# A change to a kernel

A Trainium2 kernel in raw Bass. Each change is traced through the code before it is run; then its result is given, and at the end why.

## The inputs

From the reference program:

~~~python
kernel_name = 'mk_prb_d1_jaxref_r8_05ca56'
~~~

The reference program's inputs, by name, type and shape:

~~~text
L0_attn_x: float32 [16, 256, 128]
L0_attn_conv_w: float32 [128, 1, 4]
L0_attn_conv_b: float32 [128]
L0_attn_W_r: float32 [128, 128]
L0_attn_b_r: float32 [128]
L0_attn_W_i: float32 [128, 128]
L0_attn_b_i: float32 [128]
L0_attn_log_a: float32 [128]
L0_attn_W_out: float32 [128, 128]
L0_attn_gamma: float32 [128]
L0_ffn_Wr: float32 [128, 8]
L0_ffn_W1: float32 [8, 128, 512]
L0_ffn_W2: float32 [8, 512, 128]
~~~

## The kernel

This version passes the check below. Parts that the changes do not touch are left out, as marked.

~~~python
from contextlib import ExitStack
import concourse.bass as bass
from concourse import mybir
F32 = mybir.dt.float32
I32 = mybir.dt.int32
F16 = mybir.dt.float16
BF16 = mybir.dt.bfloat16
ALU = mybir.AluOpType
ACT = mybir.ActivationFunctionType
AX_X = mybir.AxisListType.X
P = 128
B, L, D = 16, 256, 128
T = B * L
E, F = 8, 512
CAP = T // E
C = 4
J = T // C // P
NT = C * J
TC = T // C
SC = TC // L
HC = TC // 2
KF = F // P
ST = CAP // P
NS = E * ST
TAPS = 4
Q = P // C
NB = TC // Q
PARTS = 3
PART_STEP = 2.0 ** 11
LN_EPS = 1e-5
RMS_EPS = 1e-6
LOGA_FLOOR = -20.0
WR_T, WI_T, WO_T = 0, D, 2 * D
ROUTER = 3 * D
CONV_W = ROUTER + E
CONV_B, BIAS_R, BIAS_I, LOG_A = (CONV_W + TAPS + i for i in range(4))
NPAR = LOG_A + 1
def rglru_moe_kernel(nc, x, params, gamma, w1, w2, xn_rows, out):
    x_rows = x.rearrange("b l d -> (b l) d")
    out_rows = out.rearrange("b l d -> (b l) d")
    def chunk_rows(dram, c):
        return dram[c * TC:(c + 1) * TC, :].rearrange("(p j) d -> p (j d)", p=P)
    with ExitStack() as ctx:
        def sb(name, shape, dt=F32):
            return ctx.enter_context(nc.sbuf_tensor(name, shape, dt))
        def psum(name):
            return ctx.enter_context(nc.psum_tensor(name, [P, 512], F32))
        def sem(name):
            return ctx.enter_context(nc.semaphore(name))
        par = sb("par", [P, NPAR])
        gam = sb("gam", [P, D])
        w1_sb = sb("w1_sb", [P, E * F])
        w2_sb = sb("w2_sb", [P, E * KF * D])
        x_tok = sb("x_tok", [P, NT * D])
        xn_tok = sb("xn_tok", [P, NT * D])
        xnT = sb("xnT", [P, T])
        xc = sb("xc", [P, T])
        dec = sb("dec", [P, T])
        inp = sb("inp", [P, T])
        sca = sb("sca", [P, T])
        h_sb = sb("h_sb", [P, 2, KF * CAP])
        xgT = sb("xgT", [P, 2, CAP])
        ident = sb("ident", [P, P])
        same_q = sb("same_q", [P, P], BF16)
        below = sb("below", [P, P], BF16)
        earlier_q = sb("earlier_q", [P, P], BF16)
        ones = sb("ones", [P, P], BF16)
        diag = sb("diag", [P, TAPS, P])
        iota_tok = sb("iota_tok", [P, NB])
        chunk_of = sb("chunk_of", [P, 1])
        tok_id = sb("tok_id", [P, NB], F16)
        ecap = sb("ecap", [P, E])
        emask = sb("emask", [P, NB, E])
        bmask = sb("bmask", [P, E, NB])
        eps = sb("eps", [P, 3])
        quarter = eps[:, 2:3]
        stats = sb("stats", [P, NT, 6])
        mv = sb("mv", [P, NT, 2])
# ... lines 79 to 101 left out
        lo_i = sb("lo_i", [P, NB], I32)
        lo16 = sb("lo16", [P, NB], F16)
        hi16 = sb("hi16", [P, NB], F16)
        hi_eq = sb("hi_eq", [P, NS, NB], F16)
        hi_val = sb("hi_val", [P, NS, NB], F16)
        prob = sb("prob", [P, NB])
        part = sb("part", [P, PARTS, NB], F16)
        rest = sb("rest", [P, PARTS, NB])
        idx = sb("idx", [P, NS], I32)
        p_slot = sb("p_slot", [P, NS])
        p_sum = sb("p_sum", [P, NS])
        sq = sb("sq", [P, D])
        ssq = sb("ssq", [P, NT])
        rms = sb("rms", [P, NT])
        yT = sb("yT", [P, CAP])
        lgT = h_sb[:, 0, 0:C * NB * E]
        low_eq = h_sb[:, 1, :].bitcast(F16).rearrange("p (v b) -> p v b", b=NB)
        hi_part = xn_tok[:, 0:NB * PARTS * NS // 2].bitcast(F16).rearrange("p (k s b) -> p k s b", k=PARTS, s=NS)
        values = inp[:, 2 * TC:4 * TC].bitcast(F16).rearrange("p (v b) -> p v b", b=NB)
        hs = xnT
        gathered = x_tok
        attn = xn_tok
        tp = [psum("tp0"), psum("tp1")]
        gate = [psum("gate0"), psum("gate1")]
        hid = [psum("hid0"), psum("hid1")]
        two = ctx.enter_context(nc.psum_tensor("two", [P, 2 * HC], F32))
        yb, tb = two[:, 0:HC], two[:, HC:2 * HC]
        in_block = yb[:, 0:E * NB]
        before = tb[:, 0:E * NB]
        totals = tb[:, E * NB:E * NB + E]
        table = yb[:, 0:NS]
        p_table = yb[:, NS:NS + PARTS * NS]
        obank = gate
        x_in = [sem(f"x_in{c}") for c in range(C)]
        par_in = sem("par_in")
        gam_in = sem("gam_in")
        w1_in = sem("w1_in")
        w2_in = sem("w2_in")
        x_out = sem("x_out")
        xn_out = sem("xn_out")
        consts = sem("consts")
        fill = sem("fill")
        stat_done = sem("stat_done")
        aggr_done = sem("aggr_done")
        std_done = sem("std_done")
        rstd_done = sem("rstd_done")
        norm_done = sem("norm_done")
# ... lines 149 to 171 left out
        hi_part_done = sem("hi_part_done")
        p_table_done = sem("p_table_done")
        p_slot_done = sem("p_slot_done")
        yT_mm = sem("yT_mm")
        yT_done = sem("yT_done")
        coef = sem("coef")
# ... lines 178 to 187 left out
        decay_done = sem("decay_done")
        square_done = sem("square_done")
        clip_done = sem("clip_done")
        scale_done = sem("scale_done")
        gated_done = sem("gated_done")
        input_done = sem("input_done")
# ... lines 194 to 200 left out
        xg_tp = sem("xg_tp")
        xg_done = sem("xg_done")
        h_mm = sem("h_mm")
        h_done = sem("h_done")
        y_mm = sem("y_mm")
        y_done = sem("y_done")
# ... lines 207 to 209 left out
        DVE_TILES = [(0,)] * (C - 1) + [(0, 1, 4, 5)]
        ACT_TILES = [(1, 4, 5)] * (C - 1) + [(2, 6)]
        POOL_TILES = [(2, 3, 6, 7)] * (C - 1) + [(3, 7)]
        def normalised(eng, c, half):
            for done, tiles in ((norm_done, DVE_TILES), (norm_act, ACT_TILES), (norm_pool, POOL_TILES)):
                eng.wait_ge(done, sum(len(js) for js in tiles[:c]) + sum(j < 4 * (half + 1) for j in tiles[c]))
        BEFORE_ATTN = 5
        @block.sync
        def _(sp):
            for c in range(C):
                sp.dma_start(x_tok[:, c * J * D:(c + 1) * J * D], chunk_rows(x_rows, c)).then_inc(x_in[c], 16)
            for c in range(C):
                normalised(sp, c, 1)
                sp.dma_start(chunk_rows(xn_rows, c), xn_tok[:, c * J * D:(c + 1) * J * D]).then_inc(xn_out, 16)
                sp.wait_ge(x_in[c], 16)
                sp.dma_start(chunk_rows(out_rows, c), x_tok[:, c * J * D:(c + 1) * J * D]).then_inc(x_out, 16)
            sp.dma_start(w1_sb[:, :], w1).then_inc(w1_in, 16)
            sp.dma_start(w2_sb[:, :], w2).then_inc(w2_in, 16)
        EARLY_CONSTS = 3 + 1 + 4
        CONSTS = EARLY_CONSTS + 3
        POOL_CONV, PE_CONV = 2, 2
        GATE_ORDER = (0, 2, 1, 3)
        def gate_count(c):
            return 4 * GATE_ORDER.index(c)
        def convolved(eng, c, half):
            if c < POOL_CONV:
                eng.wait_ge(conv_pool, (TAPS - 1) * (c + 1))
            elif 2 * c < 2 * POOL_CONV + PE_CONV:
                eng.wait_ge(conv_done, 2 * (c - POOL_CONV) + half + 1)
            else:
                eng.wait_ge(conv_dve, c - POOL_CONV - PE_CONV // 2 + 1)
        GATES_AFTER = {0: (3,)}
        DECAY_AT = {0: (0, 1), 1: (2, 3)}
        SCALE_AT = {2: (0, 1), 3: (2, 3)}
        PROJECT_AT = {3: (1,), 4: (4,), 5: (6,)}
        PROJECT_AFTER = {2: (0,), 3: (2, 3), 4: (5,), 5: (7,)}
        @block.gpsimd
        def _(pool):
            g = nc.gpsimd
            g.memset(eps[:, 0:1], LN_EPS).then_inc(consts, 1)
            g.memset(eps[:, 1:2], RMS_EPS).then_inc(consts, 1)
            g.memset(eps[:, 2:3], 0.25).then_inc(consts, 1)
            exact = dict(allow_small_or_imprecise_dtypes=True)
            in_q = [[-Q, C], [0, Q]]
            g.memset(ident[:, :], 0.0).then_inc(fill, 1)
# ... lines 255 to 260 left out
            def normalise(c):
                pool.wait_ge(nmr_done, c + 1)
                for j in POOL_TILES[c]:
                    t = c * J + j
                    g.tensor_scalar(xn_tok[:, t * D:(t + 1) * D], x_tok[:, t * D:(t + 1) * D], rstd[:, t:t + 1],
                                    nmr[:, t:t + 1], ALU.mult, ALU.add).then_inc(norm_pool, 1)
            pool.wait_ge(fill, 4)
            g.memset(emask[:, :, 0:1], 0.0).then_inc(consts, 1)
            g.memset(bmask[:, :, 0:1], 0.0).then_inc(consts, 1)
            g.iota(ecap[:, :], [[CAP, E]], base=0, channel_multiplier=0, **exact).then_inc(consts, 1)
            g.iota(iota_tok[:, :], [[Q, NB]], base=-T // 2, channel_multiplier=1, **exact).then_inc(consts, 1)
            g.iota(values, [[1, P], [0, NB]], base=0, channel_multiplier=0, **exact).then_inc(valued, 1)
# ... lines 273 to 287 left out
            added = [0]
            def conv(c):
                dst = xc[:, c * TC:(c + 1) * TC].rearrange("d (s l) -> d s l", l=L)
                for back in range(1, TAPS):
                    src = sca[:, back * TC:(back + 1) * TC].rearrange("d (s l) -> d s l", l=L)
                    pool.wait_ge(tap_done, TAPS * c + back + 1)
                    if back > 1:
                        pool.wait_ge(conv_pool, added[0])
                    added[0] += 1
                    g.tensor_tensor(dst[:, :, back:], dst[:, :, back:], src[:, :, 0:L - back],
                                    ALU.add).then_inc(conv_pool, 1)
            normalise(3)
            for c in range(POOL_CONV):
                conv(c)
            def gather(e):
                for s in range(e * ST, (e + 1) * ST):
                    g.indirect_dma_start(gathered[:, s * D:(s + 1) * D], None, xn_rows,
                                         bass.IndirectOffsetOnAxis(ap=idx[:, s:s + 1], axis=0)
                                         ).then_inc(gather_in[e], 16)
            def scatter(e):
                pool.wait_ge(y_done, e + 1)
                for s in range(e * ST, (e + 1) * ST):
                    g.indirect_dma_start(out_rows, bass.IndirectOffsetOnAxis(ap=idx[:, s:s + 1], axis=0),
                                         gathered[:, s * D:(s + 1) * D], None,
                                         compute_op=ALU.add).then_inc(scattered, 16)
# ... lines 313 to 332 left out
        def _(pe):
            mm = nc.tensor.matmul
            pe.wait_ge(consts, 4)
            def router(n):
                c, half = n // 2, n % 2
                if n == 0:
                    pe.wait_ge(par_in, 16)
                    pe.wait_ge(psum_clear, 1)
                pe.wait_ge(xnT_done, 2 * (c + 1))
                return mm(two[c * Q:c * Q + E, half * HC:(half + 1) * HC], par[:, ROUTER:ROUTER + E],
                          xnT[:, c * TC + half * HC:c * TC + (half + 1) * HC], start=True, stop=True)
            for n in range(2 * C):
# ... lines 345 to 347 left out
                for i in range(4):
                    t = 4 * n + i
                    last = nc.tensor.transpose(tp[n % 2][:, i * P:(i + 1) * P],
                                               xn_tok[:, t * D:(t + 1) * D], ident[:, :])
                last.then_inc(tp_done, 1)
                if n % 2 == 1 and n > 1:
                    router(n - 3)
                    router(n - 2)
            router(2 * C - 2)
            router(2 * C - 1).then_inc(logits_done, 1)
            def conv(i):
                n = 2 * POOL_CONV + i
                if i == 0:
                    pe.wait_ge(diag_done, TAPS)
                elif i >= 2:
                    pe.wait_ge(conv_done, i - 1)
                cols = slice(n * HC, (n + 1) * HC)
                src = xnT[:, cols].rearrange("d (s l) -> d s l", l=L)
                dst = hid[i % 2][:, :].rearrange("d (s l) -> d s l", l=L)
                mm(hid[i % 2][:, :], diag[:, TAPS - 1, :], xnT[:, cols], start=True, stop=False)
                for back in range(1, TAPS):
                    last = mm(dst[:, :, back:], diag[:, TAPS - 1 - back, :], src[:, :, 0:L - back],
                              start=False, stop=(back == TAPS - 1))
                last.then_inc(conv_mm, 1)
            def gate_half(c, i):
                n = gate_count(c) + i
                convolved(pe, c, i % 2)
                if n >= 2:
                    pe.wait_ge(gate_free, n - 1)
                w = WR_T if i < 2 else WI_T
                mm(gate[n % 2][:, :], par[:, w:w + D], xc[:, c * TC + (i % 2) * HC:c * TC + (i % 2 + 1) * HC],
                   start=True, stop=True).then_inc(gate_mm, 1)
            def gates(c):
                for i in range(4):
                    gate_half(c, i)
            conv(0)
            pe.wait_ge(consts, CONSTS)
            pe.wait_ge(onehot_done, 1)
            oh = onehot[:, :, :].rearrange("p e b -> p (e b)")
            mm(in_block, same_q[:, :], oh, start=True, stop=True).then_inc(in_block_done, 1)
            mm(before, below[:, :], oh, start=True, stop=False)
            pe.wait_ge(row_done, 1)
            mm(before, earlier_q[:, :], in_row16[:, :].unsqueeze(2).to_broadcast([P, E, NB]), start=False, stop=True)
            mm(totals, ones[:, :], in_row16[:, :], start=True, stop=True).then_inc(before_done, 1)
            conv(1)
            gates(0)
            pe.wait_ge(hi_done, 1)
            for b in range(NB):
                pe.wait_ge(low_done, b // (NB // 2) + 1)
                last = mm(table, low_eq[:, :, b], hi_val[:, :, b], start=(b == 0), stop=(b == NB - 1))
            last.then_inc(table_done, 1)
            def p_pass():
                pe.wait_ge(hi_part_done, PARTS)
                for b in range(NB):
                    last = mm(p_table, low_eq[:, :, b], hi_part[:, :, :, b],
                              start=(b == 0), stop=(b == NB - 1))
                last.then_inc(p_table_done, 1)
            def turn(e):
                pe.wait_ge(gather_in[e], 16 * ST)
                if e >= 2:
                    pe.wait_ge(xg_done, e - 1)
                for i in range(ST):
                    s = e * ST + i
                    last = nc.tensor.transpose(tp[e % 2][:, i * P:(i + 1) * P],
                                               gathered[:, s * D:(s + 1) * D], ident[:, :])
                last.then_inc(xg_tp, 1)
            def up(e):
                pe.wait_ge(xg_done, e + 1)
                if e == 0:
                    pe.wait_ge(w1_in, 16)
                    pe.wait_ge(conv_done, PE_CONV)
                for k in range(KF):
                    n = e * KF + k
                    if n >= 2:
                        pe.wait_ge(h_done, n - 1)
                    mm(hid[n % 2][:, :], w1_sb[:, e * F + k * P:e * F + (k + 1) * P], xgT[:, e % 2, :],
                       start=True, stop=True).then_inc(h_mm, 1)
            def down(e):
                pe.wait_ge(h_done, KF * (e + 1))
                if e == 0:
                    pe.wait_ge(w2_in, 16)
                    pe.wait_ge(hi_done, 1)
                else:
                    pe.wait_ge(yT_done, e)
                for k in range(KF):
                    last = mm(tb, w2_sb[:, (e * KF + k) * D:(e * KF + k + 1) * D],
                              h_sb[:, e % 2, k * CAP:(k + 1) * CAP], start=(k == 0), stop=(k == KF - 1))
                last.then_inc(yT_mm, 1)
            def back(e):
                pe.wait_ge(yT_done, e + 1)
                if e == 0:
                    pe.wait_ge(p_slot_done, 1)
                else:
                    pe.wait_ge(y_done, e)
                for s in range(ST):
                    last = nc.tensor.transpose(yb[:, s * D:(s + 1) * D], yT[:, s * P:(s + 1) * P], ident[:, :])
                last.then_inc(y_mm, 1)
            def project(n):
                c = n // 2
                pe.wait_ge(scan_done, c + 1)
                if n >= 2:
                    pe.wait_ge(attn_done, 4 * (n - 1))
                else:
                    pe.wait_ge(gate_free, 4 * C)
                for i in range(4):
                    j = 4 * (n % 2) + i
                    last = mm(obank[n % 2][:, i * D:(i + 1) * D], hs[:, c * TC + j:(c + 1) * TC:J],
                              par[:, WO_T:WO_T + D], start=True, stop=True)
                last.then_inc(o_mm, 1)
            gates(2)
            gates(1)
# ... lines 459 to 461 left out
            for e in range(E):
                if e + 1 < E:
                    turn(e + 1)
                down(e)
                for n in PROJECT_AT.get(e, ()):
                    project(n)
                if e + 1 < E:
                    up(e + 1)
                back(e)
                for c in GATES_AFTER.get(e, ()):
                    gates(c)
                for n in PROJECT_AFTER.get(e, ()):
                    project(n)
        @block.scalar
        def _(act):
            a = nc.scalar.activation
            act.dma_start(par[:, :], params).then_inc(par_in, 16)
            act.dma_start(gam[:, :], gamma.partition_broadcast(P)).then_inc(gam_in, 16)
            def root(c):
                if c == 0:
                    act.wait_ge(consts, 3)
                act.wait_ge(aggr_done, J * (c + 1))
                a(std[:, c * J:(c + 1) * J], mv[:, c * J:(c + 1) * J, 1], ACT.Sqrt,
                  bias=eps[:, 0:1]).then_inc(std_done, 1)
            def normalise(c):
                act.wait_ge(nmr_done, c + 1)
                for j in ACT_TILES[c]:
                    t = c * J + j
                    a(xn_tok[:, t * D:(t + 1) * D], x_tok[:, t * D:(t + 1) * D], ACT.Identity,
                      scale=rstd[:, t:t + 1], bias=nmr[:, t:t + 1]).then_inc(norm_act, 1)
            def untile(n):
                c = n // 2
                act.wait_ge(tp_done, n + 1)
                dst = xnT[:, c * TC:(c + 1) * TC].rearrange("d (p j) -> d j p", j=J)
                a(dst[:, 4 * (n % 2):4 * (n % 2) + 4, :], tp[n % 2][:, :].rearrange("d (j p) -> d j p", j=4),
                  ACT.Copy).then_inc(xnT_done, 1)
            def tap(c, back):
                src = xnT[:, c * TC:(c + 1) * TC]
                k = CONV_W + TAPS - 1 - back
                if c == 0 and back == 0:
                    act.wait_ge(par_in, 16)
                if back == 0:
                    act.wait_ge(xnT_done, 2 * (c + 1))
                    ins = a(xc[:, c * TC:(c + 1) * TC], src, ACT.Identity, scale=par[:, k:k + 1],
                            bias=par[:, CONV_B:CONV_B + 1])
                else:
                    if c >= 1:
                        act.wait_ge(conv_pool, (TAPS - 1) * (c - 1) + back)
                    ins = a(sca[:, back * TC:(back + 1) * TC], src, ACT.Identity, scale=par[:, k:k + 1])
                ins.then_inc(tap_done, 1)
            nc.scalar.preload_act_table_set("natural_log_exp_and_others")
            act.wait_ge(coef, 1)
            a(lna[:, 1:2], lna[:, 0:1], ACT.Exp, scale=-1.0).then_inc(lna_act, 1)
            act.wait_ge(coef, 3)
            a(lna[:, 4:5], lna[:, 3:4], ACT.Ln).then_inc(lna_act, 1)
# ... lines 517 to 529 left out
            def biased(i):
                act.wait_ge(conv_mm, i + 1)
                n = 2 * POOL_CONV + i
                a(xc[:, n * HC:(n + 1) * HC], hid[i % 2][:, :], ACT.Identity,
                  bias=par[:, CONV_B:CONV_B + 1]).then_inc(conv_done, 1)
            def gates(c):
                if c == 0:
                    act.wait_ge(coef, 7)
                for i, (dst, bias) in enumerate(((dec, 0), (dec, 0), (inp, 1), (inp, 1))):
                    n = gate_count(c) + i
                    act.wait_ge(gate_mm, n + 1)
                    if c == 2 and i == 2:
                        act.wait_ge(low_done, 2)
                    o = c * TC + (i % 2) * HC
                    a(dst[:, o:o + HC], gate[n % 2][:, :], ACT.Tanh, bias=half_b[:, bias:bias + 1],
                      scale=0.5).then_inc(gate_free, 1)
            def decay(c):
                cols = slice(c * TC, (c + 1) * TC)
                act.wait_ge(gate_free, gate_count(c) + 2)
                a(dec[:, cols], dec[:, cols], ACT.Exp, bias=lna[:, 5:6], scale=lna[:, 5:6]).then_inc(decay_done, 1)
                act.wait_ge(decay_done, c + 1)
                act.wait_ge(conv_pool, (TAPS - 1) * POOL_CONV)
                a(sca[:, cols], dec[:, cols], ACT.Square).then_inc(square_done, 1)
            def relu(e):
                if e == 1:
                    act.wait_ge(p_table_done, 1)
                if e >= 2:
                    act.wait_ge(yT_mm, e - 1)
                for k in range(KF):
                    n = e * KF + k
                    act.wait_ge(h_mm, n + 1)
                    a(h_sb[:, e % 2, k * CAP:(k + 1) * CAP], hid[n % 2][:, :], ACT.Relu).then_inc(h_done, 1)
            def scale(c):
                cols = slice(c * TC, (c + 1) * TC)
                act.wait_ge(clip_done, c + 1)
                a(sca[:, cols], sca[:, cols], ACT.Sqrt, bias=quarter).then_inc(scale_done, 1)
            def squares(n):
                act.wait_ge(o_mm, n + 1)
                for i in range(4):
                    t = 4 * n + i
                    if t >= 1:
                        act.wait_ge(ssq_done, t)
                    a(sq[:, :], obank[n % 2][:, i * D:(i + 1) * D], ACT.Square,
                      accum_out=ssq[:, t:t + 1]).then_inc(ssq_done, 1)
                act.wait_ge(ssq_done, 4 * (n + 1))
                a(rms[:, 4 * n:4 * n + 4], ssq[:, 4 * n:4 * n + 4], ACT.Sqrt, bias=eps[:, 1:2],
                  scale=1.0 / D).then_inc(rms_std, 1)
            def columns(e):
                act.wait_ge(xg_tp, e + 1)
                if e >= 2:
                    act.wait_ge(h_mm, KF * (e - 1))
                a(xgT[:, e % 2, :], tp[e % 2][:, :], ACT.Copy).then_inc(xg_done, 1)
            def output(e):
                act.wait_ge(yT_mm, e + 1)
                if e >= 1:
                    act.wait_ge(y_mm, e)
                a(yT[:, :], tb, ACT.Copy).then_inc(yT_done, 1)
            tap(0, 1)
            tap(0, 2)
            tap(0, 3)
            tap(1, 0)
            tap(1, 1)
            biased(0)
            act.wait_ge(shift_done, 1)
            a(shifted[:, :, :], shifted[:, :, :], ACT.Exp).then_inc(exp_done, 1)
            tap(1, 2)
            biased(1)
            gates(0)
            tap(1, 3)
            gates(2)
            gates(1)
            columns(0)
            relu(0)
            for e in range(E):
                if e + 1 < E:
                    columns(e + 1)
                for c in DECAY_AT.get(e, ()):
                    decay(c)
                for c in SCALE_AT.get(e, ()):
                    scale(c)
                output(e)
                for n in PROJECT_AT.get(e, ()):
                    squares(n)
                if e + 1 < E:
                    relu(e + 1)
                for c in GATES_AFTER.get(e, ()):
                    gates(c)
                for n in PROJECT_AFTER.get(e, ()):
                    squares(n)
        @block.vector
        def _(dve):
            v = nc.vector
            for q in range(C):
                v.memset(chunk_of[q * Q:(q + 1) * Q, :], float((TC - Q) * q)).then_inc(chunked, 1)
            v.memset(two[:, :], 0.0).then_inc(psum_clear, 1)
            log_a = par[:, LOG_A:LOG_A + 1]
            def hold():
                dve.wait_ge(par_in, 16)
                v.tensor_scalar(lna[:, 0:1], log_a, LOGA_FLOOR, None, ALU.max).then_inc(coef, 1)
            def add_one():
                dve.wait_ge(lna_act, 1)
                v.tensor_scalar(lna[:, 2:3], lna[:, 1:2], 1.0, None, ALU.add).then_inc(coef, 1)
            def invert():
                dve.wait_ge(coef, 2)
                v.reciprocal(lna[:, 3:4], lna[:, 2:3]).then_inc(coef, 1)
            coefficient = {3: hold, 5: add_one, 6: invert}
            def moments(c):
                dve.wait_ge(x_in[c], 16)
                for t in range(c * J, (c + 1) * J):
                    v.bn_stats(stats[:, t, :], x_tok[:, t * D:(t + 1) * D]).then_inc(stat_done, 1)
                    if t in coefficient:
                        coefficient[t]()
                for t in range(c * J, (c + 1) * J):
                    dve.wait_ge(stat_done, t + 1)
                    v.bn_aggr(mv[:, t, :], stats[:, t, :]).then_inc(aggr_done, 1)
            def normalise(c):
                dve.wait_ge(std_done, c + 1)
                v.reciprocal(rstd[:, c * J:(c + 1) * J], std[:, c * J:(c + 1) * J]).then_inc(rstd_done, 1)
                dve.wait_ge(rstd_done, c + 1)
                cols = slice(c * J, (c + 1) * J)
                v.scalar_tensor_tensor(nmr[:, cols], mv[:, cols, 0], -1.0, rstd[:, cols], ALU.mult,
                                       ALU.mult).then_inc(nmr_done, 1)
                for j in DVE_TILES[c]:
                    t = c * J + j
                    v.tensor_scalar(xn_tok[:, t * D:(t + 1) * D], x_tok[:, t * D:(t + 1) * D], mv[:, t, 0:1],
                                    rstd[:, t:t + 1], ALU.subtract, ALU.mult).then_inc(norm_done, 1)
            moments(0)
            moments(1)
# ... lines 658 to 664 left out
            for k in range(TAPS):
                v.tensor_scalar(diag[:, k, :], ident[:, :], par[:, CONV_W + k:CONV_W + k + 1], None,
                                ALU.mult).then_inc(diag_done, 1)
            v.tensor_scalar(lna[:, 6:7], log_a, -LOGA_FLOOR, 0.0, ALU.add, ALU.min).then_inc(coef, 1)
            v.tensor_scalar(half_b[:, :], par[:, BIAS_R:BIAS_I + 1], 0.5, None, ALU.mult).then_inc(coef, 1)
            dve.wait_ge(coef, 5)
# ... lines 671 to 677 left out
            def put(ins):
                results[0] += 1
                ins.then_inc(route, 1)
                return results[0]
            def need(n):
                dve.wait_ge(route, n)
            def per_token(ap):
                return ap.unsqueeze(2).to_broadcast([P, NB, E])
            def per_token_eb(ap):
                return ap.unsqueeze(1).to_broadcast([P, E, NB])
            def per_expert(ap):
                return ap.unsqueeze(2).to_broadcast([P, E, NB])
            def over_experts(ap):
                return ap.rearrange("p e b -> p b e")
# ... lines 692 to 695 left out
            equal = put(v.tensor_tensor(eq[:, :, :], lg, per_token(top[:, :]), ALU.is_equal))
            v.tensor_tensor(shifted[:, :, :], lg, per_token(top[:, :]), ALU.subtract).then_inc(shift_done, 1)
            need(equal)
            need(put(v.tensor_tensor_scan(nth[:, :, :].rearrange("p b e -> p (b e)"),
# ... lines 700 to 747 left out
            need(slotted)
            need(put(v.tensor_tensor(slot[:, :], slot[:, :], dslot[:, :], ALU.subtract)))
            need(kept_tok)
            need(put(v.tensor_tensor(slot[:, :], slot[:, :], keep[:, :], ALU.mult)))
# ... lines 752 to 758 left out
            def per_value(ap, n):
                return ap.unsqueeze(1).to_broadcast([P, n, ap.shape[-1]])
# ... lines 761 to 765 left out
            for half in range(2):
                b = slice(half * NB // 2, (half + 1) * NB // 2)
                v.tensor_tensor(low_eq[:, :, b], values[:, :, b], per_value(lo16[:, b], P),
                                ALU.is_equal).then_inc(low_done, 1)
            dve.wait_ge(table_done, 1)
# ... lines 771 to 775 left out
            for k in range(PARTS):
                need(put(v.tensor_copy(part[:, k, :], rest[:, k, :])))
                if k + 1 < PARTS:
                    need(put(v.tensor_tensor(rest[:, k + 1, :], rest[:, k, :], part[:, k, :], ALU.subtract)))
                    need(put(v.tensor_scalar(rest[:, k + 1, :], rest[:, k + 1, :], PART_STEP, None, ALU.mult)))
            taps = [0]
            def conv(c):
                cols = slice(c * TC, (c + 1) * TC)
                src = xnT[:, cols].rearrange("d (s l) -> d s l", l=L)
                dst = xc[:, cols].rearrange("d (s l) -> d s l", l=L)
                v.tensor_scalar(xc[:, cols], xnT[:, cols], par[:, CONV_W + TAPS - 1:CONV_W + TAPS],
                                par[:, CONV_B:CONV_B + 1], ALU.mult, ALU.add).then_inc(conv_tap, 1)
                for back in range(1, TAPS):
                    taps[0] += 1
                    dve.wait_ge(conv_tap, taps[0])
                    k = CONV_W + TAPS - 1 - back
                    v.scalar_tensor_tensor(dst[:, :, back:], src[:, :, 0:L - back], par[:, k:k + 1], dst[:, :, back:],
                                           ALU.mult, ALU.add).then_inc(conv_tap if back < TAPS - 1 else conv_dve, 1)
            def high_parts():
                dve.wait_ge(xn_out, 16 * C)
                for k in range(PARTS):
                    v.tensor_tensor(hi_part[:, k, :, :], hi_eq[:, :, :], per_value(part[:, k, :], NS),
                                    ALU.mult).then_inc(hi_part_done, 1)
            def slot_probabilities():
                dve.wait_ge(p_table_done, 1)
                pt = p_table.rearrange("p (k s) -> p k s", s=NS)
                need(put(v.tensor_copy(p_sum[:, :], pt[:, PARTS - 1, :])))
                for k in range(PARTS - 2, -1, -1):
                    ins = v.scalar_tensor_tensor(p_sum[:, :] if k else p_slot[:, :], p_sum[:, :], 1.0 / PART_STEP,
                                                 pt[:, k, :], ALU.mult, ALU.add)
                    if k:
                        need(put(ins))
                    else:
                        ins.then_inc(p_slot_done, 1)
                dve.wait_ge(p_slot_done, 1)
            def clip(c):
                cols = slice(c * TC, (c + 1) * TC)
                dve.wait_ge(square_done, c + 1)
                v.tensor_scalar(sca[:, cols], sca[:, cols], 1.0, -0.25, ALU.min, ALU.mult).then_inc(clip_done, 1)
            def gated(c):
                cols = slice(c * TC, (c + 1) * TC)
                dve.wait_ge(gate_free, gate_count(c) + 4)
                if 2 * c < 2 * POOL_CONV + PE_CONV:
                    convolved(dve, c, 1)
                v.scalar_tensor_tensor(inp[:, cols], inp[:, cols], 1.0, xc[:, cols], ALU.add,
                                       ALU.mult).then_inc(gated_done, 1)
            def recur(c):
                cols = slice(c * TC, (c + 1) * TC)
                dve.wait_ge(scale_done, c + 1)
                dve.wait_ge(gated_done, c + 1)
                v.tensor_tensor(inp[:, cols], inp[:, cols], sca[:, cols], ALU.mult).then_inc(input_done, 1)
                dve.wait_ge(input_done, c + 1)
                for s in range(SC):
                    o = c * TC + s * L
                    last = v.tensor_tensor_scan(hs[:, o:o + L], dec[:, o:o + L], inp[:, o:o + L], 0.0,
                                                ALU.mult, ALU.add)
                last.then_inc(scan_done, 1)
            def weigh(e):
                dve.wait_ge(y_mm, e + 1)
                s = slice(e * ST * D, (e + 1) * ST * D)
                v.tensor_tensor(gathered[:, s].rearrange("p (s d) -> p s d", d=D),
                                yb[:, :].rearrange("p (s d) -> p s d", d=D),
                                p_slot[:, e * ST:(e + 1) * ST].unsqueeze(2).to_broadcast([P, ST, D]),
                                ALU.mult).then_inc(y_done, 1)
            def rows(n):
                dve.wait_ge(rms_std, n + 1)
                if n == 0:
                    dve.wait_ge(gam_in, 16)
                    dve.wait_ge(xn_out, 16 * C)
                v.reciprocal(rms[:, 4 * n:4 * n + 4], rms[:, 4 * n:4 * n + 4]).then_inc(rms_done, 1)
                dve.wait_ge(rms_done, n + 1)
                for i in range(4):
                    t = 4 * n + i
                    v.scalar_tensor_tensor(attn[:, t * D:(t + 1) * D], obank[n % 2][:, i * D:(i + 1) * D],
                                           rms[:, t:t + 1], gam[:, :], ALU.mult, ALU.mult).then_inc(attn_done, 1)
            high_parts()
            conv(3)
            slot_probabilities()
            gated(0)
            gated(1)
            weigh(0)
            clip(0)
            clip(1)
            gated(2)
            gated(3)
            weigh(1)
            clip(2)
            clip(3)
            recur(0)
            weigh(2)
            recur(1)
            rows(0)
            rows(1)
            recur(2)
            weigh(3)
            rows(2)
            rows(3)
            recur(3)
            rows(4)
            weigh(4)
            rows(5)
            rows(6)
            weigh(5)
            rows(7)
            weigh(6)
            weigh(7)
def kernel(**inputs):
    import numpy as _np
    import concourse.bacc as _bacc
    from concourse.bass_utils import run_bass_kernel_spmd as _run
    a = {k[3:]: _np.ascontiguousarray(v) for k, v in inputs.items()}
    params = _np.concatenate([
        a["attn_W_r"].T, a["attn_W_i"].T, a["attn_W_out"].T, a["ffn_Wr"],
        a["attn_conv_w"].reshape(D, TAPS), a["attn_conv_b"].reshape(D, 1), a["attn_b_r"].reshape(D, 1),
        a["attn_b_i"].reshape(D, 1), a["attn_log_a"].reshape(D, 1)], axis=1)
    arrays = {
        "in_x": a["attn_x"],
        "in_params": _np.ascontiguousarray(params),
        "in_gamma": a["attn_gamma"],
        "in_w1": _np.ascontiguousarray(a["ffn_W1"].transpose(1, 0, 2).reshape(P, E * F)),
        "in_w2": _np.ascontiguousarray(a["ffn_W2"].reshape(E, KF, P, D).transpose(2, 0, 1, 3).reshape(P, E * KF * D)),
    }
    nc = _bacc.Bacc("TRN2", target_bir_lowering=False, num_devices=1)
    args = [nc.dram_tensor(n, v.shape, mybir.dt.from_np(v.dtype), kind="ExternalInput").ap()
            for n, v in arrays.items()]
    xn_rows = nc.dram_tensor("xn_rows", (T, D), F32, kind="Internal").ap()
    out = nc.dram_tensor("out_0", (B, L, D), F32, kind="ExternalOutput").ap()
    rglru_moe_kernel(nc, *args, xn_rows, out)
    r = _run(nc, [arrays], core_ids=[0])
    return r.results[0]["out_0"]
~~~

## The check

Each version is built for the chip and then run in the instruction-level simulator with its race detector on. The run must end, and the outputs must be finite and agree with the reference within bounds. A version can fail by a data race, a semaphore race, a deadlock, NaN or inf, wrong values, a read of memory that it has not written, or a refusal by the build. The simulator fills memory that was never written with NaN and refuses most reads of bytes that still belong to an earlier tile. The race detector takes semaphore waits and drains, with what follows from them, as order. Queue order serves between TensorE's matmuls and transposes, except in the row-tile case below; on another engine it does not order a compute instruction's write after an earlier compute instruction's read, whatever the distance. It also counts as data races, when nothing orders them, two engines on one PSUM bank and 32-partition quadrant, reads included; two matmuls from different row tiles of one tiling mode into one bank and quadrant; and two Pool instructions in which different Q7 cores both read or both write the same 16 partitions, the cores being counted from each operand's start partition. A wait on an engine's compute instruction covers its earlier compute instructions. Most reads of SBUF or PSUM bytes last written under another tensor's name are refused, padding included.

## Change 1, to the kernel above

~~~diff
--- before.py
+++ after.py
@@ -5,6 +5,7 @@
 I32 = mybir.dt.int32
 F16 = mybir.dt.float16
 BF16 = mybir.dt.bfloat16
+F32R = mybir.dt.float32r
 ALU = mybir.AluOpType
 ACT = mybir.ActivationFunctionType
 AX_X = mybir.AxisListType.X
@@ -20,6 +21,7 @@
 SC = TC // L
 HC = TC // 2
 KF = F // P
+WW = F + KF * D
 ST = CAP // P
 NS = E * ST
 TAPS = 4
@@ -35,7 +37,7 @@
 CONV_W = ROUTER + E
 CONV_B, BIAS_R, BIAS_I, LOG_A = (CONV_W + TAPS + i for i in range(4))
 NPAR = LOG_A + 1
-def rglru_moe_kernel(nc, x, params, gamma, w1, w2, xn_rows, out):
+def rglru_moe_kernel(nc, x, params, gamma, weights, xn_rows, out):
     x_rows = x.rearrange("b l d -> (b l) d")
     out_rows = out.rearrange("b l d -> (b l) d")
     def chunk_rows(dram, c):
@@ -49,8 +51,9 @@
             return ctx.enter_context(nc.semaphore(name))
         par = sb("par", [P, NPAR])
         gam = sb("gam", [P, D])
-        w1_sb = sb("w1_sb", [P, E * F])
-        w2_sb = sb("w2_sb", [P, E * KF * D])
+        w_raw = sb("w_raw", [P, 2, WW])
+        w_hi = sb("w_hi", [P, 2, WW], F32R)
+        w_lo = sb("w_lo", [P, 2, WW], F32R)
         x_tok = sb("x_tok", [P, NT * D])
         xn_tok = sb("xn_tok", [P, NT * D])
         xnT = sb("xnT", [P, T])
@@ -58,8 +61,10 @@
         dec = sb("dec", [P, T])
         inp = sb("inp", [P, T])
         sca = sb("sca", [P, T])
-        h_sb = sb("h_sb", [P, 2, KF * CAP])
-        xgT = sb("xgT", [P, 2, CAP])
+        h_hi = sb("h_hi", [P, KF * CAP], F32R)
+        h_lo = sb("h_lo", [P, KF * CAP], F32R)
+        xg_hi = sb("xg_hi", [P, CAP], F32R)
+        xg_lo = sb("xg_lo", [P, CAP], F32R)
         ident = sb("ident", [P, P])
         same_q = sb("same_q", [P, P], BF16)
         below = sb("below", [P, P], BF16)
@@ -114,8 +119,8 @@
         ssq = sb("ssq", [P, NT])
         rms = sb("rms", [P, NT])
         yT = sb("yT", [P, CAP])
-        lgT = h_sb[:, 0, 0:C * NB * E]
-        low_eq = h_sb[:, 1, :].bitcast(F16).rearrange("p (v b) -> p v b", b=NB)
+        lgT = dec[:, TC:2 * TC]
+        low_eq = sb("low_eq", [P, P, NB], F16)
         hi_part = xn_tok[:, 0:NB * PARTS * NS // 2].bitcast(F16).rearrange("p (k s b) -> p k s b", k=PARTS, s=NS)
         values = inp[:, 2 * TC:4 * TC].bitcast(F16).rearrange("p (v b) -> p v b", b=NB)
         hs = xnT
@@ -132,11 +137,15 @@
         table = yb[:, 0:NS]
         p_table = yb[:, NS:NS + PARTS * NS]
         obank = gate
+        hbank = [hid[0], hid[1], tp[1]]
         x_in = [sem(f"x_in{c}") for c in range(C)]
         par_in = sem("par_in")
         gam_in = sem("gam_in")
-        w1_in = sem("w1_in")
-        w2_in = sem("w2_in")
+        w_in = [sem("w_in0"), sem("w_in1")]
+        w_hi_done = sem("w_hi_done")
+        w_lo_done = sem("w_lo_done")
+        xg_lo_done = sem("xg_lo_done")
+        h_lo_done = sem("h_lo_done")
         x_out = sem("x_out")
         xn_out = sem("xn_out")
         consts = sem("consts")
@@ -223,8 +232,10 @@
                 sp.dma_start(chunk_rows(xn_rows, c), xn_tok[:, c * J * D:(c + 1) * J * D]).then_inc(xn_out, 16)
                 sp.wait_ge(x_in[c], 16)
                 sp.dma_start(chunk_rows(out_rows, c), x_tok[:, c * J * D:(c + 1) * J * D]).then_inc(x_out, 16)
-            sp.dma_start(w1_sb[:, :], w1).then_inc(w1_in, 16)
-            sp.dma_start(w2_sb[:, :], w2).then_inc(w2_in, 16)
+            for e in range(E):
+                if e >= 2:
+                    sp.wait_ge(w_lo_done, e - 1)
+                sp.dma_start(w_raw[:, e % 2, :], weights[:, e * WW:(e + 1) * WW]).then_inc(w_in[e % 2], 16)
         EARLY_CONSTS = 3 + 1 + 4
         CONSTS = EARLY_CONSTS + 3
         POOL_CONV, PE_CONV = 2, 2
@@ -239,10 +250,10 @@
             else:
                 eng.wait_ge(conv_dve, c - POOL_CONV - PE_CONV // 2 + 1)
         GATES_AFTER = {0: (3,)}
-        DECAY_AT = {0: (0, 1), 1: (2, 3)}
-        SCALE_AT = {2: (0, 1), 3: (2, 3)}
-        PROJECT_AT = {3: (1,), 4: (4,), 5: (6,)}
-        PROJECT_AFTER = {2: (0,), 3: (2, 3), 4: (5,), 5: (7,)}
+        DECAY_AT = {0: (0,), 1: (2, 1), 2: (3,)}
+        SCALE_AT = {3: (0, 1), 4: (2, 3)}
+        PROJECT_AT = {4: (1,), 5: (4,)}
+        PROJECT_AFTER = {3: (0,), 4: (2, 3), 5: (5, 6), 6: (7,)}
         @block.gpsimd
         def _(pool):
             g = nc.gpsimd
@@ -404,34 +415,39 @@
                 last.then_inc(p_table_done, 1)
             def turn(e):
                 pe.wait_ge(gather_in[e], 16 * ST)
-                if e >= 2:
-                    pe.wait_ge(xg_done, e - 1)
+                if e >= 1:
+                    pe.wait_ge(xg_lo_done, e)
                 for i in range(ST):
                     s = e * ST + i
-                    last = nc.tensor.transpose(tp[e % 2][:, i * P:(i + 1) * P],
+                    last = nc.tensor.transpose(tp[0][:, i * P:(i + 1) * P],
                                                gathered[:, s * D:(s + 1) * D], ident[:, :])
                 last.then_inc(xg_tp, 1)
             def up(e):
-                pe.wait_ge(xg_done, e + 1)
+                pe.wait_ge(xg_lo_done, e + 1)
+                pe.wait_ge(w_lo_done, e + 1)
                 if e == 0:
-                    pe.wait_ge(w1_in, 16)
                     pe.wait_ge(conv_done, PE_CONV)
                 for k in range(KF):
                     n = e * KF + k
-                    if n >= 2:
-                        pe.wait_ge(h_done, n - 1)
-                    mm(hid[n % 2][:, :], w1_sb[:, e * F + k * P:e * F + (k + 1) * P], xgT[:, e % 2, :],
-                       start=True, stop=True).then_inc(h_mm, 1)
+                    if n >= 3:
+                        pe.wait_ge(h_lo_done, n - 2)
+                    b = hbank[n % 3][:, :]
+                    w = slice(k * P, (k + 1) * P)
+                    mm(b, w_hi[:, e % 2, w], xg_hi[:, :], start=True, stop=False)
+                    mm(b, w_hi[:, e % 2, w], xg_lo[:, :], start=False, stop=False)
+                    mm(b, w_lo[:, e % 2, w], xg_hi[:, :], start=False, stop=True).then_inc(h_mm, 1)
             def down(e):
-                pe.wait_ge(h_done, KF * (e + 1))
                 if e == 0:
-                    pe.wait_ge(w2_in, 16)
                     pe.wait_ge(hi_done, 1)
                 else:
                     pe.wait_ge(yT_done, e)
                 for k in range(KF):
-                    last = mm(tb, w2_sb[:, (e * KF + k) * D:(e * KF + k + 1) * D],
-                              h_sb[:, e % 2, k * CAP:(k + 1) * CAP], start=(k == 0), stop=(k == KF - 1))
+                    pe.wait_ge(h_lo_done, KF * e + k + 1)
+                    w = slice(F + k * D, F + (k + 1) * D)
+                    f = slice(k * CAP, (k + 1) * CAP)
+                    mm(tb, w_hi[:, e % 2, w], h_hi[:, f], start=(k == 0), stop=False)
+                    mm(tb, w_hi[:, e % 2, w], h_lo[:, f], start=False, stop=False)
+                    last = mm(tb, w_lo[:, e % 2, w], h_hi[:, f], start=False, stop=(k == KF - 1))
                 last.then_inc(yT_mm, 1)
             def back(e):
                 pe.wait_ge(yT_done, e + 1)
@@ -550,19 +566,22 @@
                 act.wait_ge(decay_done, c + 1)
                 act.wait_ge(conv_pool, (TAPS - 1) * POOL_CONV)
                 a(sca[:, cols], dec[:, cols], ACT.Square).then_inc(square_done, 1)
+                act.wait_ge(square_done, c + 1)
+                a(sca[:, cols], sca[:, cols], ACT.Relu, bias=quarter, scale=-0.25).then_inc(clip_done, 1)
             def relu(e):
-                if e == 1:
-                    act.wait_ge(p_table_done, 1)
-                if e >= 2:
-                    act.wait_ge(yT_mm, e - 1)
                 for k in range(KF):
                     n = e * KF + k
                     act.wait_ge(h_mm, n + 1)
-                    a(h_sb[:, e % 2, k * CAP:(k + 1) * CAP], hid[n % 2][:, :], ACT.Relu).then_inc(h_done, 1)
+                    a(h_hi[:, k * CAP:(k + 1) * CAP], hbank[n % 3][:, :], ACT.Relu).then_inc(h_done, 1)
+            def lead(e):
+                act.wait_ge(w_in[e % 2], 16 * (e // 2 + 1))
+                if e >= 2:
+                    act.wait_ge(yT_mm, e - 1)
+                a(w_hi[:, e % 2, :], w_raw[:, e % 2, :], ACT.Copy).then_inc(w_hi_done, 1)
             def scale(c):
                 cols = slice(c * TC, (c + 1) * TC)
                 act.wait_ge(clip_done, c + 1)
-                a(sca[:, cols], sca[:, cols], ACT.Sqrt, bias=quarter).then_inc(scale_done, 1)
+                a(sca[:, cols], sca[:, cols], ACT.Sqrt).then_inc(scale_done, 1)
             def squares(n):
                 act.wait_ge(o_mm, n + 1)
                 for i in range(4):
@@ -576,9 +595,7 @@
                   scale=1.0 / D).then_inc(rms_std, 1)
             def columns(e):
                 act.wait_ge(xg_tp, e + 1)
-                if e >= 2:
-                    act.wait_ge(h_mm, KF * (e - 1))
-                a(xgT[:, e % 2, :], tp[e % 2][:, :], ACT.Copy).then_inc(xg_done, 1)
+                a(xg_hi[:, :], tp[0][:, :], ACT.Copy).then_inc(xg_done, 1)
             def output(e):
                 act.wait_ge(yT_mm, e + 1)
                 if e >= 1:
@@ -597,8 +614,10 @@
             gates(0)
             tap(1, 3)
             gates(2)
+            lead(0)
             gates(1)
             columns(0)
+            lead(1)
             relu(0)
             for e in range(E):
                 if e + 1 < E:
@@ -612,6 +631,8 @@
                     squares(n)
                 if e + 1 < E:
                     relu(e + 1)
+                if e + 2 < E:
+                    lead(e + 2)
                 for c in GATES_AFTER.get(e, ()):
                     gates(c)
                 for n in PROJECT_AFTER.get(e, ()):
@@ -808,10 +829,20 @@
                     else:
                         ins.then_inc(p_slot_done, 1)
                 dve.wait_ge(p_slot_done, 1)
-            def clip(c):
-                cols = slice(c * TC, (c + 1) * TC)
-                dve.wait_ge(square_done, c + 1)
-                v.tensor_scalar(sca[:, cols], sca[:, cols], 1.0, -0.25, ALU.min, ALU.mult).then_inc(clip_done, 1)
+            def weights_rest(e):
+                dve.wait_ge(w_hi_done, e + 1)
+                v.tensor_tensor(w_lo[:, e % 2, :], w_raw[:, e % 2, :], w_hi[:, e % 2, :].bitcast(F32),
+                                ALU.subtract).then_inc(w_lo_done, 1)
+            def columns_rest(e):
+                dve.wait_ge(xg_done, e + 1)
+                v.tensor_tensor(xg_lo[:, :], tp[0][:, :], xg_hi[:, :].bitcast(F32), ALU.subtract).then_inc(xg_lo_done, 1)
+            def hidden_rest(e):
+                for k in range(KF):
+                    n = e * KF + k
+                    f = slice(k * CAP, (k + 1) * CAP)
+                    dve.wait_ge(h_done, n + 1)
+                    v.scalar_tensor_tensor(h_lo[:, f], hbank[n % 3][:, :], 0.0, h_hi[:, f].bitcast(F32), ALU.max,
+                                           ALU.subtract).then_inc(h_lo_done, 1)
             def gated(c):
                 cols = slice(c * TC, (c + 1) * TC)
                 dve.wait_ge(gate_free, gate_count(c) + 4)
@@ -849,36 +880,27 @@
                     v.scalar_tensor_tensor(attn[:, t * D:(t + 1) * D], obank[n % 2][:, i * D:(i + 1) * D],
                                            rms[:, t:t + 1], gam[:, :], ALU.mult, ALU.mult).then_inc(attn_done, 1)
             high_parts()
-            conv(3)
+            weights_rest(0)
+            columns_rest(0)
+            weights_rest(1)
             slot_probabilities()
-            gated(0)
-            gated(1)
-            weigh(0)
-            clip(0)
-            clip(1)
-            gated(2)
-            gated(3)
-            weigh(1)
-            clip(2)
-            clip(3)
-            recur(0)
-            weigh(2)
-            recur(1)
-            rows(0)
-            rows(1)
-            recur(2)
-            weigh(3)
-            rows(2)
-            rows(3)
-            recur(3)
-            rows(4)
-            weigh(4)
-            rows(5)
-            rows(6)
-            weigh(5)
-            rows(7)
-            weigh(6)
-            weigh(7)
+            hidden_rest(0)
+            DVE_AT = {0: ((conv, 3),), 1: ((gated, 0), (gated, 2)), 2: ((gated, 1), (gated, 3)),
+                      3: ((rows, 0), (recur, 1)), 4: ((rows, 2), (rows, 3)), 5: ((rows, 5),)}
+            DVE_AFTER = {2: ((recur, 0),), 3: ((rows, 1), (recur, 2),), 4: ((recur, 3), (rows, 4)),
+                         5: ((rows, 6), (rows, 7))}
+            for e in range(E):
+                if e + 1 < E:
+                    columns_rest(e + 1)
+                for n in DVE_AT.get(e, ()):
+                    n[0](n[1])
+                if e + 1 < E:
+                    hidden_rest(e + 1)
+                weigh(e)
+                if e + 2 < E:
+                    weights_rest(e + 2)
+                for n in DVE_AFTER.get(e, ()):
+                    n[0](n[1])
 def kernel(**inputs):
     import numpy as _np
     import concourse.bacc as _bacc
@@ -892,8 +914,9 @@
         "in_x": a["attn_x"],
         "in_params": _np.ascontiguousarray(params),
         "in_gamma": a["attn_gamma"],
-        "in_w1": _np.ascontiguousarray(a["ffn_W1"].transpose(1, 0, 2).reshape(P, E * F)),
-        "in_w2": _np.ascontiguousarray(a["ffn_W2"].reshape(E, KF, P, D).transpose(2, 0, 1, 3).reshape(P, E * KF * D)),
+        "in_weights": _np.ascontiguousarray(_np.concatenate([
+            a["ffn_W1"].transpose(1, 0, 2),
+            a["ffn_W2"].reshape(E, KF, P, D).transpose(2, 0, 1, 3).reshape(P, E, KF * D)], axis=2).reshape(P, E * WW)),
     }
     nc = _bacc.Bacc("TRN2", target_bir_lowering=False, num_devices=1)
     args = [nc.dram_tensor(n, v.shape, mybir.dt.from_np(v.dtype), kind="ExternalInput").ap()
~~~

### Trace

1. The diff, in order.
- `F32R` and `WW = F + KF * D` = 512 + 512 = 1024. The signature takes one `weights`.
- `w1_sb`/`w2_sb` become `w_raw`, `w_hi`, `w_lo`, each [P, 2, 1024].
- `h_sb`/`xgT` become `h_hi`, `h_lo`, `xg_hi`, `xg_lo`. `lgT` moves to `dec`; `low_eq` gets its own tensor.
- `hbank = [hid[0], hid[1], tp[1]]`; new semaphores `w_in`, `w_hi_done`, `w_lo_done`, `xg_lo_done`, `h_lo_done`.
- SP streams weights per expert.
- The tables `DECAY_AT`, `SCALE_AT`, `PROJECT_AT`, `PROJECT_AFTER` change.
- PE: `turn`, `up`, `down` use three-term products.
- ACT: `decay` gains a Relu that counts `clip_done`; `relu`, `lead`, `scale`, `columns` change.
- DVE: `clip` goes; three `_rest` functions come; a new loop order with `DVE_AT`/`DVE_AFTER`.
- The host packs the weights.

2. Space. Removed per partition: 16384 + 16384 (weights) + 16384 (`h_sb`) + 4096 (`xgT`) = 53248 bytes. Added: 3 × 8192 + 2 × 8192 + 2 × 2048 + 8192 (`low_eq`, 128 × 32 × 2) = 53248. The total does not move.

3. Does `lgT` in `dec[:, TC:2 * TC]` meet `gates(1)`? ACT's Tanh into `dec` chunk 1 waits `gate_mm` of PE's `gates(1)`, issued after PE's waits `low_done` 1 and 2. Those cover the earlier DVE routing that reads `lg`. The lines that fill `lgT` are left out. The bytes stay under `dec`'s name, and nothing printed writes chunk 1 earlier.

4. Weight ring. DMA e ≥ 2 waits `w_lo_done` e-1, the count of `weights_rest(e-2)`, itself behind `w_hi_done`; both readers of the `w_raw` slot are finished. `lead(e)` waits `w_in[e % 2]` at 16·(e//2+1): e = 2 gives 32, e = 7 gives 64. Each parity has its own semaphore and one DMA in flight. The Trainium skill, on why a DMA increments by 16, asks for just that. `lead(e)` also waits `yT_mm` e-1, so `down(e-2)` and the earlier `up(e-2)` have read `w_hi`/`w_lo`. Closed.

5. PSUM banks. `up` at n ≥ 3 waits `h_lo_done` n-2, the DVE read of trip n-3 on bank n % 3; that DVE read follows ACT's via `h_done`. For n = 4: wait 2, bank `hid[1]`, last trip 1. For n = 31: wait 29, trip 28. First use of `tp[1]` at n = 2: `router` waited `xnT_done` 8, so its untile reads are past. `tp[0]`: ACT reads, then DVE after `xg_done`, then `turn(e)` waits `xg_lo_done` e. ACT and DVE never share a bank at once here. Closed.

6. Single-buffered operands. `columns(e+1)` overwrites `xg_hi` after `xg_tp` e+2, from `turn(e+1)`, which PE issues after `up(e)`; a wait on it covers those matmuls. `relu(e+1)` overwrites `h_hi` after `h_mm` of `up(e+1)`, behind `down(e)`. Both hold.

7. Operands. `columns_rest`, `hidden_rest` each have one PSUM input and one SBUF input; the Trainium skill's PSUM page allows at most one tensor input from PSUM. The F32R operands are written as F32R by ACT and DVE. Nothing illegal shows.

8. Start order: DVE runs `slot_probabilities` before `hidden_rest(0)`, while `up(0)` at n = 3 waits `h_lo_done` 1. Does `p_pass` precede `up(0)`? The three lines after `gates(1)` on PE are left out, so this stays open and carries no verdict.

9. Loop trip e = 0. ACT: `columns(1)` needs `turn(1)`, which needs `xg_lo_done` 1. Then `decay(0)`: `gate_free` ≥ 2, Exp counts `decay_done` to 1, wait ≥ 1 passes; Square counts `square_done` to 1, wait ≥ 1 passes; Relu counts `clip_done` to 1. `output(0)`, `relu(1)`, `lead(2)`, `gates(3)` follow; `conv(3)` on DVE precedes `hidden_rest(1)`, so PE's `gates(3)` gets `conv_dve` 1. Trip 0 runs through.

10. Trip e = 1 on ACT. `DECAY_AT = {0: (0,), 1: (2, 1), 2: (3,)}` now calls `decay(2)` before `decay(1)`. In `decay(2)`: `act.wait_ge(gate_free, gate_count(c) + 2)` is 4 + 2 = 6, passed. The Exp then does `.then_inc(decay_done, 1)`: 1 becomes 2. The next line is `act.wait_ge(decay_done, c + 1)` = 3. Who supplies the third? Printed increments of `decay_done` stand only inside `decay`, on ACT; the next is in `decay(1)`, later in the same ACT stream. ACT waits for an increment behind its own wait. The old table ran 0, 1, 2, 3, so count and c + 1 agreed; the diff changes the order without changing the wait.

11. Could a left-out line raise `decay_done`? The unseen ACT lines precede `biased`, in code that passed with counts 1 to 4; an extra increment elsewhere is not shown, and none is to be expected for a count of decays. The `square_done` wait inside `decay(2)`, also c + 1 = 3 against count 2, would stop in the same way.

12. What stops with it: `output(1)` never counts `yT_done` 2, so PE stalls in `back(1)` or earlier, and DVE follows. The later `clip_done` waits in `scale` see all four counts only if ACT had moved on, so they do not matter.

13. Weighing. The weight ring, banks and operand reuse are ordered. Step 8 is only possible; step 10 is certain on every schedule, since one in-order stream waits on its own later instruction. The forecast is a hang at `decay(2)`.

Verdict before the run: it deadlocks (chance of passing: 3 in 100).

### Result

The version deadlocked.

~~~text
DeadlockException: Deadlock detected!
simulate(): machine quiescent with 18 timeline(s) still parked — deadlock:
  Core 0: ACT waits for an instruction of its own.
  Core 0: ACT is stuck at I-1179 (EventSemaphore, just before kernel.py:568): decay_done (Sem160) is 2 and must be >= 3.
~~~

## Trying a fix

Step 10 found it: `decay(2)` waits `decay_done` >= 3 at 2, `decay(1)` behind it. Chunk order keeps all `c + 1` waits true. `gated` had the same order slip. `rows(0)`, 2, 3, 5, 7 likewise precede `hidden_rest` calls that their `squares` need; those `rows` move later.

~~~diff
--- before.py
+++ after.py
@@ -251,5 +251,5 @@
                 eng.wait_ge(conv_dve, c - POOL_CONV - PE_CONV // 2 + 1)
         GATES_AFTER = {0: (3,)}
-        DECAY_AT = {0: (0,), 1: (2, 1), 2: (3,)}
+        DECAY_AT = {0: (0,), 1: (1, 2), 2: (3,)}
         SCALE_AT = {3: (0, 1), 4: (2, 3)}
         PROJECT_AT = {4: (1,), 5: (4,)}
@@ -886,8 +886,9 @@
             slot_probabilities()
             hidden_rest(0)
-            DVE_AT = {0: ((conv, 3),), 1: ((gated, 0), (gated, 2)), 2: ((gated, 1), (gated, 3)),
-                      3: ((rows, 0), (recur, 1)), 4: ((rows, 2), (rows, 3)), 5: ((rows, 5),)}
-            DVE_AFTER = {2: ((recur, 0),), 3: ((rows, 1), (recur, 2),), 4: ((recur, 3), (rows, 4)),
-                         5: ((rows, 6), (rows, 7))}
+            DVE_AT = {0: ((conv, 3),), 1: ((gated, 0), (gated, 1)), 2: ((gated, 2), (gated, 3)),
+                      3: ((recur, 1),)}
+            DVE_AFTER = {2: ((recur, 0),), 3: ((rows, 0), (rows, 1), (recur, 2)),
+                         4: ((rows, 2), (rows, 3), (recur, 3), (rows, 4)),
+                         5: ((rows, 5), (rows, 6)), 6: ((rows, 7),)}
             for e in range(E):
                 if e + 1 < E:
~~~

`decay` now counts 1 to 4 in chunk order. In trip 3, `up(4)` at n = 19 needs `h_lo_done` 17, so `rows(0)` could not precede `hidden_rest(4)`; it now follows. Each `project` still finds its `attn_done` and `scan_done`. No space or semaphore is added. The left-out Pool lines and the untested float32r products carry the remaining risk, in order and values. Chance of passing: 80 in 100.

The patched version passed the check.

The patch cures the hang and clears the second cycle, though the patched version was not run on a chip. It gives up decaying chunk 2 before chunk 1. The `gated` swap was not needed: `recur(1)` waits `gated_done` 2, which `gated(2)` could supply, but `recur(0)` had already waited `input_done` 1, counted after `gated(1)`. No run tested any hunk alone.

## Why change 1 failed

The deciding rule is in the code: `c + 1` is the right count only when calls run in chunk order. The old `DECAY_AT` did so, which kept `decay_done` and `square_done` in step with their waits.

The second cycle, found by reading and never run, has its own rule: an in-order stream must not wait for a result that needs its own later work. `rows(0)` stood before `hidden_rest(4)`, while `squares(0)` stands on ACT behind `relu(4)`, which needs all of `up(4)`. Before the change the fixed DVE order held no `hidden_rest`, and for a free bank `up` waited on `h_done`, from ACT.

A chip would hang too: the wait can never be met, and the Trainium skill's page on hangs lists unsatisfiable semaphore waits as a cause.

The trace in hindsight. The cause was reached, and step 10 decided it. The remark in step 11 on `square_done` also recounts. One slip does not bear on the verdict: step 1 lists `turn` among the three-term products, but `turn` still makes plain transposes, with a new wait and all into `tp[0]`.

Step 8 left the place of `p_pass` open because lines were left out; ACT had passed `relu(0)` and `relu(1)` when it reached `decay(2)`, so the start-up did not block. Step 11 rested partly on left-out lines, and the result bears it out.

The trace did not walk `DVE_AT` and `DVE_AFTER` beyond trip 0. It so missed the cycle through `rows(0)` at e = 3 and those of the same kind through `rows(2)`, `rows(3)`, `rows(5)` and `rows(7)`, which the patched version does not have.

To carry over. When a table reorders calls whose waits use the chunk index as a count, run the semaphore through the new order call by call. Then walk the other engines' new orders for a wait placed before the work that its producer needs.
